# Attention set-up and operand staging: Q/K parts routed through a DRAM scratch with fewer, larger stack DMAs, and start-up loads and memsets reordered behind separate semaphores

A Trainium2 kernel in raw Bass, reviewed for correctness before it was run.

## The reference

~~~python
import numpy as np
import jax
import jax.numpy as jnp
def _softmax(x, axis=-1):
    return jax.nn.softmax(x, axis=axis)
def _gelu(x):
    return jax.nn.gelu(x, approximate=True)
def _silu(x):
    return jax.nn.silu(x)
def _sigmoid(x):
    return jax.nn.sigmoid(x)
def _layernorm(x, axis=-1, eps=1e-05):
    m = jnp.mean(x, axis=axis, keepdims=True)
    v = jnp.var(x, axis=axis, keepdims=True)
    return (x - m) / jnp.sqrt(v + eps)
def _scatter_add(tgt, idx, src, axis=0):
    return tgt.at[idx].add(src)
def _segment_sum(src, seg, n):
    return jax.ops.segment_sum(src, seg, n)
kernel_name = 'mk_seq_preln_d1_jaxref_r8_2e1bd5'
def setup_inputs(seed: int=0):
    np.random.seed(seed)
    _w = jnp.asarray
    def _L0_attn_setup():
        import math
        import jax, jax.numpy as jnp
        import numpy as np
        H = 16
        EPS = 1e-06
        def _rmsnorm(x, w):
            xf = x.astype(jnp.float32)
            y = xf * jax.lax.rsqrt(jnp.mean(xf * xf, axis=-1, keepdims=True) + EPS)
            return (y * w).astype(x.dtype)
        key = jax.random.key(seed)
        ks = jax.random.split(key, 4)
        B, S, D = (4, 192, 256)
        return {'x': jax.random.normal(ks[0], (B, S, D), jnp.float32), 'w_qkv': jax.random.normal(ks[1], (D, 3 * D), jnp.float32) * (1.0 / math.sqrt(D)), 'b_qkv': jnp.zeros((3 * D,), jnp.float32), 'q_ln_w': jnp.ones((D,), jnp.float32), 'k_ln_w': jnp.ones((D,), jnp.float32), 'w_out': jax.random.normal(ks[2], (D, D), jnp.float32) * (1.0 / math.sqrt(D)), 'b_out': jnp.zeros((D,), jnp.float32)}
    _L0_attn_in = _L0_attn_setup()
    def _L0_ffn_setup():
        import jax, jax.numpy as jnp
        import numpy as np
        HIDDEN = 256
        INTER = 688
        LUT_SIZE = 16
        def _ghost_linear(x, idx, lut):
            w = lut[idx]
            return jnp.einsum('bsh,oh->bso', x, w)
        key = jax.random.key(seed)
        k_x, k_lut, k_g, k_u, k_d = jax.random.split(key, 5)
        x = jax.random.normal(k_x, (2, 512, HIDDEN), dtype=jnp.float32)
        lut = jax.random.normal(k_lut, (LUT_SIZE,), dtype=jnp.float32) * 0.02
        gate_idx = jax.random.randint(k_g, (INTER, HIDDEN), 0, LUT_SIZE, dtype=jnp.int32)
        up_idx = jax.random.randint(k_u, (INTER, HIDDEN), 0, LUT_SIZE, dtype=jnp.int32)
        down_idx = jax.random.randint(k_d, (HIDDEN, INTER), 0, LUT_SIZE, dtype=jnp.int32)
        return {'x': x, 'lut': lut, 'gate_idx': gate_idx, 'up_idx': up_idx, 'down_idx': down_idx}
    _L0_ffn_in = _L0_ffn_setup()
    _d = {'L0_attn_x': _L0_attn_in['x'], 'L0_attn_w_qkv': _L0_attn_in['w_qkv'], 'L0_attn_b_qkv': _L0_attn_in['b_qkv'], 'L0_attn_q_ln_w': _L0_attn_in['q_ln_w'], 'L0_attn_k_ln_w': _L0_attn_in['k_ln_w'], 'L0_attn_w_out': _L0_attn_in['w_out'], 'L0_attn_b_out': _L0_attn_in['b_out'], 'L0_ffn_lut': _L0_ffn_in['lut'], 'L0_ffn_gate_idx': _L0_ffn_in['gate_idx'], 'L0_ffn_up_idx': _L0_ffn_in['up_idx'], 'L0_ffn_down_idx': _L0_ffn_in['down_idx']}
    _x0 = _d['L0_attn_x']
    _d['L0_attn_x'] = jax.random.normal(jax.random.fold_in(jax.random.key(seed), 1), (4, 1024, 256), dtype=_x0.dtype)
    del _x0
    return _d
def reference(L0_attn_x, L0_attn_w_qkv, L0_attn_b_qkv, L0_attn_q_ln_w, L0_attn_k_ln_w, L0_attn_w_out, L0_attn_b_out, L0_ffn_lut, L0_ffn_gate_idx, L0_ffn_up_idx, L0_ffn_down_idx):
    def _L0_attn_ref(x, w_qkv, b_qkv, q_ln_w, k_ln_w, w_out, b_out):
        import math
        import jax, jax.numpy as jnp
        import numpy as np
        H = 16
        EPS = 1e-06
        def _rmsnorm(x, w):
            xf = x.astype(jnp.float32)
            y = xf * jax.lax.rsqrt(jnp.mean(xf * xf, axis=-1, keepdims=True) + EPS)
            return (y * w).astype(x.dtype)
        B, S, D = x.shape
        hd = D // H
        scale = 1.0 / math.sqrt(hd)
        qkv = x @ w_qkv + b_qkv
        q, k, v = jnp.split(qkv, 3, axis=-1)
        q = _rmsnorm(q, q_ln_w)
        k = _rmsnorm(k, k_ln_w)
        q = q.reshape(B, S, H, hd).transpose(0, 2, 1, 3)
        k = k.reshape(B, S, H, hd).transpose(0, 2, 1, 3)
        v = v.reshape(B, S, H, hd).transpose(0, 2, 1, 3)
        scores = jnp.einsum('bhqd,bhkd->bhqk', q, k) * scale
        min_val = jnp.finfo(scores.dtype).min
        causal = jnp.tril(jnp.ones((S, S), dtype=bool))
        scores = jnp.where(causal[None, None], scores, min_val)
        probs = jax.nn.softmax(scores, axis=-1)
        out = jnp.einsum('bhqk,bhkd->bhqd', probs, v)
        out = out.transpose(0, 2, 1, 3).reshape(B, S, D)
        return out @ w_out + b_out
    def _L0_ffn_ref(x, lut, gate_idx, up_idx, down_idx):
        import jax, jax.numpy as jnp
        import numpy as np
        HIDDEN = 256
        INTER = 688
        LUT_SIZE = 16
        def _ghost_linear(x, idx, lut):
            w = lut[idx]
            return jnp.einsum('bsh,oh->bso', x, w)
        gate = _ghost_linear(x, gate_idx, lut)
        up = _ghost_linear(x, up_idx, lut)
        h = jax.nn.silu(gate) * up
        return _ghost_linear(h, down_idx, lut)
    x = L0_attn_x
    x = x + _L0_attn_ref(_layernorm(x, axis=-1), L0_attn_w_qkv, L0_attn_b_qkv, L0_attn_q_ln_w, L0_attn_k_ln_w, L0_attn_w_out, L0_attn_b_out)
    x = x + _L0_ffn_ref(_layernorm(x, axis=-1), L0_ffn_lut, L0_ffn_gate_idx, L0_ffn_up_idx, L0_ffn_down_idx)
    return x
_drawn_inputs = setup_inputs
def setup_inputs(seed=0):
    import zlib
    import numpy as np
    out = dict(_drawn_inputs(seed))
    spreads = {'L0_attn_b_qkv': (0.0, 0.1),
     'L0_attn_q_ln_w': (1.0, 0.6),
     'L0_attn_k_ln_w': (1.0, 0.587),
     'L0_attn_b_out': (0.0, 0.1)}
    factors = {}
    for name, (base, spread) in spreads.items():
        noise = np.random.default_rng([zlib.crc32(name.encode()), seed]).standard_normal(out[name].shape)
        drawn = base * np.exp(spread * noise) if base else spread * noise
        out[name] = jnp.asarray(drawn.astype(out[name].dtype))
    for name, factor in factors.items():
        out[name] = (out[name] * factor).astype(out[name].dtype)
    return out
~~~

## The kernel before

This version passed the check below.

Parts that the change does not touch are left out, as marked.

~~~python
from contextlib import ExitStack
import concourse.bass as bass
from concourse import mybir
F32 = mybir.dt.float32
F32R = mybir.dt.float32r
BF16 = mybir.dt.bfloat16
I32 = mybir.dt.int32
ALU = mybir.AluOpType
ACT = mybir.ActivationFunctionType
AX_X = mybir.AxisListType.X
P = 128
BANK = 512
MASKED = -1.0e30
LEAST = -3.0e38
class Tally:
    def __init__(self, eng):
        self.eng, self.seen = eng, {}
    def __call__(self, sem, by=1):
        name = sem.name
        self.seen[name] = (sem, self.seen.get(name, (sem, 0))[1] + by)
        return self.seen[name][1]
    def count(self, sem):
        return self.seen.get(sem.name, (sem, 0))[1]
    def settle(self):
        self.eng.drain()
        for sem, n in self.seen.values():
            self.eng.sem_inc(sem, -n)
        self.seen = {}
def layer_kernel(nc, x, w_qkv, b_qkv, q_ln_w, k_ln_w, w_out, b_out, lut, gate_idx, up_idx, down_idx, out):
    B, S, D = x.shape
    H = 16
    HD = D // H
    INTER = gate_idx.shape[0]
    NLUT = lut.shape[0]
    KD = D // P
    RT = S // P
    GH = 4
    NG = H // GH
    QC = 256
    NQC = S // QC
    NTERM = 6
    Q_PART = [0, 0, 0, 1, 1, 2]
    K_PART = [0, 1, 2, 0, 1, 0]
    KROWS = NTERM * HD
    SROWS = KROWS + 3
    OC = (INTER + P - 1) // P
    OCP = OC * P
    LAST = INTER - (OC - 1) * P
    WCOLS = 2 * KD * OCP + OC * D
    UP0, DOWN0 = KD * OCP, 2 * KD * OCP
    NCH = WCOLS // BANK
    LUTB = NCH // (B - 1)
    assert NCH % (B - 1) == 0 and RT == 8 and KD == 2 and D == 256
    CH = 512
    NCHUNK = B * S // CH
    TC = CH // P
    UNITS = [(qc, kt) for qc in range(NQC) for kt in range(2 * qc + 2)]
    NU = len(UNITS)
    CHUNK_END = {UNITS.index((qc, 2 * qc + 1)): qc for qc in range(NQC)}
# ... lines 60 to 65 left out
    FILLS = [
# ... lines 67 to 76 left out
    NF = len(FILLS) * GH
    FILL_UNITS = 12
    PER = NF // FILL_UNITS
    ORDER = []
# ... lines 81 to 85 left out
    STATS_UNIT = FILL_UNITS
# ... lines 87 to 110 left out
    TAIL = [("C", NG - 1, NQC - 1), ("OT", 3), ("OP", 6), ("OP", 7)]
    with ExitStack() as ctx:
        def sb(name, shape, dt=F32):
            return ctx.enter_context(nc.sbuf_tensor(name, shape, dt))
        def sem(name):
            return ctx.enter_context(nc.semaphore(name))
# ... lines 117 to 154 left out
        with ExitStack() as attention:
            def sba(name, shape, dt=F32):
                return attention.enter_context(nc.sbuf_tensor(name, shape, dt))
            sqj = sba("sqj", [P, 2, D], BF16)
            qkraw = sba("qkraw", [P, 2, 2 * D])
            qkn = sba("qkn", [P, 2 * D])
            parts = sba("parts", [P, 3, 4, S], BF16)
            rest = sba("rest", [P, 2, BANK])
            qs = [sba(f"qs{g}", [P, GH, S], BF16) for g in range(NG)]
            ks = [sba(f"ks{g}", [P, GH, S], BF16) for g in range(NG)]
            vaug = sba("vaug", [P, RT, H, 32])
        whi = sb("whi", [P, WCOLS], F32R)
        wlo = sb("wlo", [P, WCOLS], F32R)
        xTh = sb("xTh", [P, 2, KD, CH], F32R)
        xTl = sb("xTl", [P, 2, KD, CH], F32R)
        hhi = sb("hhi", [P, OC, CH], F32R)
        hlo = sb("hlo", [P, OC, CH], F32R)
        x2_dram = nc.dram_tensor("x2_scratch", (B * S, D), F32, kind="Internal").ap()
        sc = ctx.enter_context(nc.psum_tensor("sc", [P, 2, GH, QC], F32))
        mx = ctx.enter_context(nc.psum_tensor("mx", [P, 2, BANK], F32))
        ov = ctx.enter_context(nc.psum_tensor("ov", [P, BANK], F32))
        ms = ctx.enter_context(nc.psum_tensor("ms", [P, BANK], F32))
        scf = sc[:].rearrange("p a h q -> p (a h q)")
        MISC = [ms[:, :]] + [scf[:, BANK * i:BANK * (i + 1)] for i in range(3)]
        consts_in, x_in = sem("consts_in"), sem("x_in")
        bias_cut_ready, bias_placed, made = sem("bias_cut_ready"), sem("bias_placed"), sem("made")
        dve_made = sem("dve_made")
        idx_in, idx_used = [sem("idx_in0"), sem("idx_in1")], sem("idx_used")
        idx_cast, idx_bank, idx_bank_free = sem("idx_cast"), sem("idx_bank"), sem("idx_bank_free")
        xin_used = sem("xin_used")
        xn_ready, xn_free = sem("xn_ready"), sem("xn_free")
        misc_free = [sem(f"misc_free{i}") for i in range(4)]
        misc_act, misc_dve = sem("misc_act"), sem("misc_dve")
        var_ready, rstd_ready = sem("var_ready"), sem("rstd_ready")
        ss_ready, rs_ready, qkn_ready = sem("ss_ready"), sem("rs_ready"), sem("qkn_ready")
        p1_ready, r1_ready, p2_ready, rest_free = sem("p1_ready"), sem("r1_ready"), sem("p2_ready"), sem("rest_free")
        parts_ready = sem("parts_ready")
        stack_ready = [sem(f"stack_ready{g}") for g in range(NG)]
        stack_free = sem("stack_free")
        fill_ready, fill_free = sem("fill_ready"), sem("fill_free")
        mcut_ready, mcutT_ready = sem("mcut_ready"), sem("mcutT_ready")
        shift_ready = sem("shift_ready")
        sc_ready = sem("sc_ready")
        exp_full, exp_diag, masked = sem("exp_full"), sem("exp_diag"), sem("masked")
        av_done, oT_ready = sem("av_done"), sem("oT_ready")
        xres_in = [sem("xres_in0"), sem("xres_in1")]
        x2_ready = sem("x2_ready")
        x2_stored = [sem("x2_stored0"), sem("x2_stored1")]
        picked_ready, picked_free, lut_done = sem("picked_ready"), sem("picked_free"), sem("lut_done")
        dve_self, pool_self = sem("dve_self"), sem("pool_self")
        f_x2_in = [sem("f_x2_in0"), sem("f_x2_in1")]
        f_x2_used = sem("f_x2_used")
# ... lines 207 to 221 left out
        idx_i = probs[:, :, :, :].rearrange("p a h q -> p a (h q)").bitcast(I32)
        bias_row = attn[0:3, 0:4, :].rearrange("p a d -> p (a d)")
        bias_rest = attn[0:3, 4:8, :].rearrange("p a d -> p (a d)")
        bias_cut = picked[0:3, :, :].bitcast(BF16)
        idx_bf = oT[:, :, :].rearrange("p a q -> p (a q)").bitcast(BF16)
        GB = [scf[:, 0:BANK], scf[:, BANK:2 * BANK]]
        UB = [scf[:, 2 * BANK:3 * BANK], scf[:, 3 * BANK:4 * BANK]]
        YB = [mx[:, 0, :], mx[:, 1, :]]
        TB = [ov[:, :], ms[:, :]]
        block = ctx.enter_context(nc.Block())
        @block.sync
        def _(sp):
            n = Tally(sp)
            sp.dma_start(xin[:, :, :], x_rows[0]).then_inc(x_in, 16)
            sp.dma_start(bias_row[:, 0:3 * D], b_qkv.partition_broadcast(3)).then_inc(consts_in, 16)
            sp.dma_start(bias_row[:, 3 * D:], b_out.partition_broadcast(3)).then_inc(consts_in, 16)
            sp.dma_start(lnw[:, 0:D], q_ln_w.partition_broadcast(P)).then_inc(consts_in, 16)
            sp.dma_start(lnw[:, D:], k_ln_w.partition_broadcast(P)).then_inc(consts_in, 16)
            sp.dma_start(wqkv[:, :, :], w_qkv.rearrange("(k p) n -> p k n", p=P)).then_inc(consts_in, 16)
            sp.dma_start(wout[:, :, :], w_out.rearrange("(k p) n -> p k n", p=P)).then_inc(consts_in, 16)
            sp.dma_start(lut_sb[:, :], lut.partition_broadcast(P)).then_inc(consts_in, 16)
            sp.wait_ge(bias_cut_ready, 1)
            for i in range(3):
                sp.dma_start(bias[i:i + 1, :], bias_cut[i:i + 1, i, :]).then_inc(bias_placed, 16)
            def stack(g):
                p0 = (g % 2) * (GH * HD)
                for dst, half, terms in ((qs[g], g // 2, Q_PART), (ks[g], 2 + g // 2, K_PART)):
                    for h in range(GH):
                        for j, part in enumerate(terms):
                            sp.dma_start(dst[HD * j:HD * (j + 1), h, :],
                                         parts[p0 + HD * h:p0 + HD * (h + 1), part, half, :]
                                         ).then_inc(stack_ready[g], 16)
            def shift(g):
                sp.wait_ge(mcutT_ready, n(mcutT_ready))
                for i in range(3):
                    sp.dma_start(qs[g][KROWS + i:KROWS + i + 1, :, :].rearrange("p h (t n) -> p (h t) n", n=P),
                                 mcutT[32 * i:32 * (i + 1), :]).then_inc(shift_ready, 16)
            sp.sem_inc(stack_free, 1)
            sp.wait_ge(parts_ready, n(parts_ready))
            for g in range(NG - 1):
                stack(g)
            shift(0)
            def body(b, nxt):
                if nxt:
                    sp.wait_ge(xin_used, n(xin_used))
                    sp.dma_start(xin[:, :, :], x_rows[b + 1]).then_inc(x_in, 16)
                sp.wait_ge(stack_free, n(stack_free))
                stack(NG - 1)
                shift(1)
                shift(2)
                if nxt:
                    sp.wait_ge(stack_free, n(stack_free))
                    sp.wait_ge(parts_ready, n(parts_ready))
                    stack(0)
                shift(3)
                if nxt:
                    sp.wait_ge(stack_free, n(stack_free))
                    stack(1)
                    sp.wait_ge(stack_free, n(stack_free))
                    stack(2)
                else:
                    sp.wait_ge(stack_free, n(stack_free, NG - 1))
                r0 = b * S
                for t in range(2):
                    sp.dma_start(xres[:, t, :], x_flat[bass.ds(r0 + t * P, P), :]).then_inc(xres_in[t], 16)
                for t in range(RT):
                    if t == 4 and nxt:
                        shift(0)
                    sp.wait_ge(x2_ready, n(x2_ready))
                    sp.dma_start(x2_dram[bass.ds(r0 + t * P, P), :], x2t[:, t % 2, :]).then_inc(x2_stored[t % 2], 16)
                    if t + 2 < RT:
                        sp.dma_start(xres[:, t % 2, :],
                                     x_flat[bass.ds(r0 + (t + 2) * P, P), :]).then_inc(xres_in[t % 2], 16)
# ... lines 295 to 304 left out
            def ffn_pair(i, more):
                for c in range(2):
# ... lines 307 to 310 left out
                    if more:
                        sp.wait_ge(f_x2_used, n(f_x2_used))
                        sp.dma_start(x2f[:, c], x2_dram[bass.ds(r0 + 2 * CH, CH), :].rearrange("(t p) d -> p t d", p=P)
                                     ).then_inc(f_x2_in[c], 16)
                n.settle()
            with sp.Fori(0, NCHUNK // 2 - 1) as i:
                ffn_pair(i, True)
            ffn_pair(NCHUNK // 2 - 1, False)
        @block.gpsimd
        def _(pool):
            n = Tally(pool)
            nc.gpsimd.memset(ident[:, :], 0.0).then_inc(pool_self, 1)
            pool.wait_ge(pool_self, 1)
            nc.gpsimd.affine_select(out=ident[:, :], in_=ident[:, :], compare_op=ALU.not_equal, fill=1.0, base=0,
                                    pattern=[[-1, P]], channel_multiplier=1).then_inc(pool_self, 1)
            pool.wait_ge(pool_self, 2)
            nc.gpsimd.tensor_copy(identb[:, :], ident[:, :])
            nc.gpsimd.memset(causal[:, :], 0.0).then_inc(pool_self, 1)
            pool.wait_ge(pool_self, 3)
            tri = causal[:, BANK - P:]
            nc.gpsimd.affine_select(out=tri, in_=tri, compare_op=ALU.is_ge, fill=MASKED, base=0,
                                    pattern=[[-1, P]], channel_multiplier=1)
            nc.gpsimd.memset(vaug[:, :, :, :].rearrange("p t h c -> p (t h c)"), 0.0).then_inc(pool_self, 1)
            pool.wait_ge(pool_self, 4)
            nc.gpsimd.memset(vaug[:, :, :, HD:HD + 1], 1.0)
            nc.gpsimd.memset(mfull[:, :], LEAST)
            nc.gpsimd.memset(minus_half[:, :], -0.5)
            nc.gpsimd.memset(wlook[:, :], 0.0)
            nc.gpsimd.memset(tick[:, :], 0.0)
            pool.drain().then_inc(made, 1)
            n.settle()
            def last_part(t):
                pool.wait_ge(p2_ready, n(p2_ready))
                r = rest[:, t % 2, :].rearrange("p (a r) -> p a r", a=4)
                cols = slice(t * P, (t + 1) * P)
                nc.gpsimd.tensor_tensor(parts[:, 2, :, cols], r, parts[:, 1, :, cols],
                                        ALU.subtract).then_inc(rest_free, 1)
                if t == RT - 1:
                    pool.drain().then_inc(parts_ready, 1)
            def roots_of_rows(m):
                pool.wait_ge(var_ready, n(var_ready))
                nc.gpsimd.tensor_tensor(rstd[:, 0:m], var[:, 0:m], minus_half[:, 0:m], ALU.pow).then_inc(rstd_ready, 1)
            def roots_of_qk(t):
                pool.wait_ge(ss_ready, n(ss_ready))
                nc.gpsimd.tensor_scalar(sse[:, t % 2, :], ss[:, t % 2, :], D * 1e-6, None, ALU.add).then_inc(pool_self, 1)
                pool.wait_ge(pool_self, n(pool_self))
                nc.gpsimd.tensor_tensor(rs[:, t % 2, :], sse[:, t % 2, :], minus_half[:, 0:2],
                                        ALU.pow).then_inc(rs_ready, 1)
            pool.sem_inc(pool_self, -4)
            roots_of_rows(RT)
            for kind, t in ORDER:
                if kind == "QK":
                    roots_of_qk(t)
                elif kind == "T":
                    last_part(t)
            n.settle()
            def body(b, nxt):
                jobs = place_jobs(nxt)
                step = 0
                for u in range(NG * NU):
                    l = u % NU
                    if is_diag(l):
                        pool.wait_ge(exp_diag, n(exp_diag))
                        p = probs[:, u % 2, :, 0:P]
                        nc.gpsimd.affine_select(out=p, in_=p, compare_op=ALU.is_ge, fill=0.0, base=0,
                                                pattern=[[0, GH], [1, P]], channel_multiplier=-1).then_inc(masked, 1)
                    for job in jobs[u - 1] if u else []:
                        if job[0] == "T":
                            last_part(job[1])
                        elif job[0] == "QK":
                            roots_of_qk(job[1])
                    if nxt and u == STATS_UNIT + 1:
                        roots_of_rows(RT)
                    if nxt and FILL_UNITS <= l < FILL_UNITS + 6:
                        for _ in range(2):
                            i = step % LUTB
                            pool.wait_ge(picked_ready, n(picked_ready))
                            w = wlook[:, bass.ds((b * LUTB + i) * BANK, BANK)]
                            nc.gpsimd.tensor_tensor(w, w, picked[:, step % 3, :], ALU.add).then_inc(picked_free, 1)
                            step += 1
                n.settle()
            with pool.Fori(0, B - 1) as b:
                body(b, True)
            body(B - 1, False)
            pool.drain().then_inc(lut_done, 1)
            roots_of_rows(TC)
            n.settle()
# ... lines 398 to 403 left out
        def _(act):
            n = Tally(act)
            def x_part(t):
                act.wait_ge(misc_act, n(misc_act))
                k = bank()
                nc.scalar.copy(xnT[:, :, t * P:(t + 1) * P],
                               MISC[k][:, 0:D].rearrange("p (k r) -> p k r", k=KD)).then_inc(misc_free[k], 1)
            def qk_part(t):
                act.wait_ge(misc_act, n(misc_act))
                k = bank()
                nc.scalar.copy(qkraw[:, t % 2, :], MISC[k])
# ... lines 415 to 418 left out
            def t_part(t):
                act.wait_ge(misc_act, n(misc_act))
                k = bank()
                nc.scalar.copy(parts[:, 0, :, t * P:(t + 1) * P],
                               MISC[k].rearrange("p (a r) -> p a r", a=4)).then_inc(p1_ready, 1)
            def second_part(t):
                act.wait_ge(r1_ready, n(r1_ready))
                nc.scalar.copy(parts[:, 1, :, t * P:(t + 1) * P],
                               rest[:, t % 2, :].rearrange("p (a r) -> p a r", a=4)).then_inc(p2_ready, 1)
            turn = [0]
            NB = 4
# ... lines 430 to 435 left out
            IDX = [(src, oc * P, min(P, INTER - oc * P), D) for src in (gate_idx, up_idx) for oc in range(OC)]
            IDX += [(down_idx, hb * P, P, INTER) for hb in range(KD)]
            def load_indices(m):
                src, r0, rows, wide = IDX[m]
                if m >= 2:
                    act.wait_ge(idx_used, n(idx_used))
                act.dma_start(idx_i[0:rows, m % 2, 0:wide], src[r0:r0 + rows, :]).then_inc(idx_in[m % 2], 16)
            load_indices(0)
            load_indices(1)
            act.wait_ge(made, 1)
            for kind, t in ORDER:
                if kind == "X":
                    x_part(t)
                elif kind == "QK":
                    qk_part(t)
                else:
                    t_part(t)
                    second_part(t)
            for m in range(2, len(IDX)):
                load_indices(m)
            n.settle()
            def body(b, nxt):
                nonlocal NB
                NB = 1
                jobs = place_jobs(nxt)
                def out_chunk(u):
                    act.wait_ge(av_done, u + 1)
                    c = u // NU * NQC + CHUNK_END[u % NU]
                    nc.scalar.copy(oT[:, c % 2, :], ov[:, 0:QC]).then_inc(oT_ready, 1)
                def job_part(job):
                    kind = job[0]
                    if kind == "V":
                        act.wait_ge(misc_act, n(misc_act))
                        nc.scalar.copy(vaug[:, job[1], :, 0:HD],
                                       ms[:, 0:D].rearrange("p (h c) -> p h c", h=H)).then_inc(misc_free[0], 1)
                    elif kind == "X":
# ... lines 472 to 476 left out
                    elif kind == "OT":
                        act.wait_ge(misc_act, n(misc_act))
                        nc.scalar.copy(attnT[:, :, :, :].rearrange("p t k r -> p (t k r)"),
                                       ms[:, :]).then_inc(misc_free[0], 1)
                for u in range(NG * NU):
                    l = u % NU
                    if u >= 2:
                        if (l - 2) % NU in CHUNK_END:
                            out_chunk(u - 2)
                        act.wait_ge(av_done, u - 1)
                    n(av_done)
                    act.wait_ge(sc_ready, n(sc_ready))
                    w = width(l)
                    s = sc[:, u % 2, :, 0:w]
# ... lines 491 to 504 left out
            def x_high(c, p):
                act.wait_ge(f_tr_ready, n(f_tr_ready))
                nc.scalar.copy(xTh[:, c, :, 2 * p * P:2 * (p + 1) * P].rearrange("p k (t r) -> p t k r", t=2),
                               TB[p].rearrange("p (t k r) -> p t k r", t=2, k=KD)).then_inc(f_xhi_ready, 1)
            act.wait_ge(lut_done, 1)
            act.wait_ge(stacks_read, 1)
            nc.scalar.copy(whi[:, :], wlook[:, :]).then_inc(f_w_hi, 1)
            for p in range(2):
                x_high(0, p)
            n.settle()
            def ffn_pair(more):
                for c in range(2):
                    for oc in range(OC):
                        act.wait_ge(f_gu_ready, n(f_gu_ready))
                        nc.scalar.activation(silu[:, oc % 2, :], GB[oc % 2], ACT.Silu).then_inc(f_silu_ready, 1)
                        if oc in (2, 4) and (more or c == 0):
                            x_high(1 - c, oc // 2 - 1)
                n.settle()
            with act.Fori(0, NCHUNK // 2 - 1) as i:
                ffn_pair(True)
            ffn_pair(False)
        @block.vector
        def _(dve):
            n = Tally(dve)
            def own():
                nc.vector.engine_nop().then_inc(dve_self, 1)
                dve.wait_ge(dve_self, n(dve_self))
            def signal(s):
                nc.vector.engine_nop().then_inc(s, 1)
            nc.vector.memset(ones3[:, :], 1.0)
            for g in range(NG):
                nc.vector.memset(ks[g][KROWS:SROWS, :, :], 1.0)
            dve.wait_ge(consts_in, 16 * 7)
            dve.wait_ge(made, 1)
            nc.vector.tensor_scalar(lnw[:, 0:D], lnw[:, 0:D], float(D ** 0.5) / float(HD ** 0.5), None, ALU.mult)
            nc.vector.tensor_scalar(lnw[:, D:], lnw[:, D:], float(D ** 0.5), None, ALU.mult)
            nc.vector.tensor_copy(bias_cut[:, 0, :], bias_row[:, :])
            own()
            nc.vector.tensor_tensor(bias_rest[:, :], bias_row[:, :], bias_cut[:, 0, :], ALU.subtract)
            own()
            nc.vector.tensor_copy(bias_cut[:, 1, :], bias_rest[:, :])
            own()
            nc.vector.tensor_tensor(bias_cut[:, 2, :], bias_rest[:, :], bias_cut[:, 1, :],
                                    ALU.subtract).then_inc(bias_cut_ready, 1)
            def row_stats(rows):
                for t, row in enumerate(rows):
                    nc.vector.bn_stats(stats[:, t, :], row)
                own()
                for t in range(len(rows)):
                    nc.vector.bn_aggr(mv[:, t, :], stats[:, t, :])
                own()
                nc.vector.tensor_scalar(var[:, 0:len(rows)], mv[:, 0:len(rows), 1], 1e-5, None, ALU.add).then_inc(var_ready, 1)
            def normed(to, row, t):
                return nc.vector.tensor_scalar(to, row, mv[:, t, 0:1], rstd[:, t:t + 1], ALU.subtract, ALU.mult)
            def batch_stats():
                dve.wait_ge(x_in, n(x_in, 16))
                row_stats([xin[:, t, :] for t in range(RT)])
            def norm_tile(t):
                if t == 0:
                    dve.wait_ge(rstd_ready, n(rstd_ready))
# ... lines 565 to 575 left out
            def t_part(t):
# ... lines 577 to 579 left out
                nc.vector.tensor_tensor(rest[:, t % 2, :].rearrange("p (a r) -> p a r", a=4),
                                        MISC[k].rearrange("p (a r) -> p a r", a=4),
                                        parts[:, 0, :, t * P:(t + 1) * P], ALU.subtract).then_inc(misc_free[k], 1)
                signal(r1_ready)
                if t + 1 < RT:
# ... lines 585 to 598 left out
            def cut_maxima():
# ... lines 600 to 606 left out
                nc.vector.tensor_tensor(mrest[:, 1, :], mrest[:, 0, :], mcut[:, 0, :], ALU.subtract)
                own()
                nc.vector.tensor_copy(mcut[:, 1, :], mrest[:, 1, :])
                own()
                nc.vector.tensor_tensor(mcut[:, 2, :], mrest[:, 1, :], mcut[:, 1, :],
                                        ALU.subtract).then_inc(mcut_ready, 1)
# ... lines 613 to 617 left out
            turn = [0]
            NB = 4
            def bank():
                k = turn[0] % NB
                turn[0] += 1
                return k
            dve.sem_inc(xn_free, 2)
            dve.sem_inc(rest_free, 2)
            batch_stats()
            nc.vector.memset(idxT[:, :], -1.0)
            norm_tile(0)
            for kind, t in ORDER:
                if kind == "X" and t + 1 < RT:
                    norm_tile(t + 1)
                if (kind, t) == ("QK", 0):
                    qk_norm(0)
                if kind == "T":
                    t_part(t)
                else:
                    turn[0] += 1
            n.settle()
            turn[0] = 0
            IDX = []
            for src_col in (0, UP0):
                for oc in range(OC):
                    rows = P if oc < OC - 1 else LAST
                    IDX.append((rows, [(src_col + k * OCP + oc * P, rows, P, k) for k in range(KD)]))
            for hb in range(KD):
                IDX.append((P, [(DOWN0 + oc * D + hb * P, P, P if oc < OC - 1 else LAST, oc) for oc in range(OC)]))
            seq = 0
            for m, (rows, blocks) in enumerate(IDX):
                wide = INTER if m >= 2 * OC else D
                dve.wait_ge(idx_in[m % 2], n(idx_in[m % 2], 16))
                nc.vector.tensor_copy(idx_bf[0:rows, 0:wide], idx_i[0:rows, m % 2, 0:wide]).then_inc(idx_cast, 1)
                if m + 2 < len(IDX):
                    signal(idx_used)
                for col, cols, prt, k in blocks:
                    seq += 1
                    dve.wait_ge(idx_bank, seq)
                    last = nc.vector.tensor_copy(idxT[0:prt, col:col + cols],
                                                 MISC[seq % 2][0:prt, 0:cols // 2].bitcast(BF16))
                    last.then_inc(idx_bank_free, 1)
# ... lines 660 to 662 left out
            NB = 1
# ... lines 664 to 668 left out
            def body(b, nxt):
                jobs = place_jobs(nxt)
                step = 0
                def job_part(job):
# ... lines 673 to 677 left out
                    elif kind == "C":
# ... lines 679 to 683 left out
                        nc.vector.tensor_tensor(
                            attn[:, 2 * qc:2 * qc + 2, g * GH * HD:(g + 1) * GH * HD].rearrange("p t (h c) -> p t h c", h=GH),
                            o[:, :, :, 0:HD], rden[:, :, :].unsqueeze(3).broadcast_to([P, 2, GH, HD]),
                            ALU.mult).then_inc(misc_free[0], 1)
                    elif kind == "OP":
                        t = job[1]
# ... lines 690 to 695 left out
                for u in range(NG * NU):
# ... lines 697 to 712 left out
                    if nxt and FILL_UNITS <= l < FILL_UNITS + 6:
                        for _ in range(2):
                            i, j = step % LUTB, step // LUTB
                            dve.wait_ge(picked_free, n(picked_free))
                            nc.vector.tensor_scalar(picked[:, step % 3, :], idxT[:, bass.ds((b * LUTB + i) * BANK, BANK)],
                                                    float(j), lut_sb[:, j:j + 1], ALU.is_equal,
                                                    ALU.mult).then_inc(picked_ready, 1)
                            step += 1
                for job in jobs[NG * NU - 1] + TAIL:
# ... lines 722 to 750 left out
            dve.wait_ge(f_w_hi, 1)
            nc.vector.tensor_tensor(wlo[:, :], wlook[:, :], whi[:, :].bitcast(F32), ALU.subtract).then_inc(f_w_ready, 1)
            x_low(0, 0)
            x_low(0, 1)
            n.settle()
            def ffn_pair(more):
                for c in range(2):
                    ahead = more or c == 0
                    for oc in range(OC):
# ... lines 760 to 765 left out
                        nc.vector.tensor_tensor(hhi[:, oc, :], silu[:, oc % 2, :], UB[oc % 2],
                                                ALU.mult).then_inc(f_gu_free, 1)
                        own()
                        nc.vector.tensor_tensor(hlo[:, oc, :], hf[:, oc % 2, :], hhi[:, oc, :].bitcast(F32),
# ... lines 770 to 787 left out
        def _(pe):
# ... lines 789 to 793 left out
            NB = 4
# ... lines 795 to 843 left out
            def scores(g, l, u):
# ... lines 845 to 847 left out
                if l == 0:
                    pe.wait_ge(shift_ready, n(shift_ready, 48))
                for h in range(GH):
                    last = nc.tensor.matmul(sc[:, u % 2, h, 0:w], ks[g][0:SROWS, h, kt * P:(kt + 1) * P],
                                            qs[g][0:SROWS, h, q0:q0 + w], start=True, stop=True)
                last.then_inc(sc_ready, 1)
            pe.sem_inc(fill_free, 2)
            for k in range(4):
                pe.sem_inc(misc_free[k], 1)
            pe.wait_ge(made, 1)
            pe.wait_ge(consts_in, 16 * 7)
            pe.wait_ge(bias_placed, 48)
            for kind, t in ORDER:
                {"X": transpose_rows, "QK": qk, "T": transpose_qk}[kind](t)
            for k in range(NB):
                evacuated(k)
            n.settle()
            seq = 0
            for m in range(2 * OC + KD):
                pe.wait_ge(idx_cast, m + 1)
                blocks = KD if m < 2 * OC else OC
                rows = LAST if m < 2 * OC and m % OC == OC - 1 else P
                for kb in range(blocks):
                    cols = LAST if m >= 2 * OC and kb == OC - 1 else P
                    if seq >= 2:
                        pe.wait_ge(idx_bank_free, seq - 1)
                    seq += 1
                    nc.tensor.transpose(MISC[seq % 2][0:cols, 0:rows // 2].bitcast(BF16),
                                        idx_bf[0:rows, kb * P:kb * P + cols], identb[0:rows, 0:rows]).then_inc(idx_bank, 1)
            pe.wait_ge(idx_bank_free, seq)
            pe.wait_ge(stack_ready[0], n(stack_ready[0], 48 * 16))
            for f in range(NF):
                fill(f, 0)
            NB, turn[0] = 1, 0
            transpose_maxima()
            scores(0, 0, 0)
            scores(0, 1, 1)
            n.settle()
            def body(b, nxt):
                jobs = place_jobs(nxt)
                total = NG * NU
                def job_part(job):
                    kind = job[0]
                    if kind == "V":
                        project(job[1], 2 * D, 3 * D, misc_act)
                    elif kind == "X":
                        transpose_rows(job[1])
                    elif kind == "QK":
                        qk(job[1])
                    elif kind == "T":
                        if job[1] == 0:
                            pe.wait_ge(stack_ready[NG - 1], n(stack_ready[NG - 1], 48 * 16))
                        transpose_qk(job[1])
                    elif kind == "N":
                        transpose_maxima()
                    elif kind == "C":
                        _, g, qc = job
                        m = misc_turn(bank())
                        for i in range(2):
                            last = nc.tensor.transpose(m[:, i * P:(i + 1) * P],
                                                       oT[:, (g * NQC + qc) % 2, i * P:(i + 1) * P], ident[:, :])
                        last.then_inc(misc_dve, 1)
                    elif kind == "OT":
                        m = misc_turn(bank())
                        for i in range(2):
                            for k in range(KD):
                                last = nc.tensor.transpose(m[:, (i * KD + k) * P:(i * KD + k + 1) * P],
                                                           attn[:, 2 * job[1] + i, k * P:(k + 1) * P], ident[:, :])
                        last.then_inc(misc_act, 1)
                    elif kind == "OP":
                        m = misc_turn(bank())
                        nc.tensor.matmul(m[:, 0:D], ones3[:, :], bias[:, 3 * D:], start=True, stop=False)
                        for k in range(KD):
                            last = nc.tensor.matmul(m[:, 0:D], attnT[:, job[1] % 2, k, :], wout[:, k, :],
                                                    start=False, stop=k == KD - 1)
                        last.then_inc(misc_dve, 1)
                for u in range(total):
                    g, l = divmod(u, NU)
                    if l < FILL_UNITS and (nxt or g < NG - 1):
                        nextg = (g + 1) % NG
                        if l == 0 and not (nextg == NG - 1 and nxt):
                            pe.wait_ge(stack_ready[nextg], n(stack_ready[nextg], 48 * 16))
                        for f in range(PER * l, PER * (l + 1)):
                            fill(f, nextg)
                    for job in jobs[u]:
                        job_part(job)
                    if is_diag(l):
                        pe.wait_ge(masked, n(masked))
                    else:
                        pe.wait_ge(exp_full, n(exp_full))
                    if u + 2 < total:
                        scores((u + 2) // NU, (u + 2) % NU, u + 2)
                    elif nxt:
                        scores(0, (u + 2) % NU, u + 2)
                    if g == 0 and u < 8:
                        evacuated(0)
                    qc, kt = UNITS[l]
                    if kt == 0 and u > 0:
                        pe.wait_ge(oT_ready, n(oT_ready))
                    w = width(l)
# ... lines 948 to 1014 left out
_INS = ['L0_attn_x', 'L0_attn_w_qkv', 'L0_attn_b_qkv', 'L0_attn_q_ln_w', 'L0_attn_k_ln_w', 'L0_attn_w_out',
        'L0_attn_b_out', 'L0_ffn_lut', 'L0_ffn_gate_idx', 'L0_ffn_up_idx', 'L0_ffn_down_idx']
def kernel(**inputs):
# ... lines 1018 to 1023 left out
    for name in _INS:
        a = _np.ascontiguousarray(inputs[name])
        arrays[f"in_{name}_dram"] = a
        args.append(nc.dram_tensor(f"in_{name}_dram", a.shape, _mybir.dt.from_np(a.dtype), kind="ExternalInput").ap())
    shape = inputs['L0_attn_x'].shape
    args.append(nc.dram_tensor("out_0_dram", shape, _mybir.dt.float32, kind="ExternalOutput").ap())
# ... lines 1030 to 1033 left out
~~~

## The change

The change shortens the kernel's start. Loads are split over `bias_in`, `weights_in` and `consts_in` so that each engine waits only for what it reads, and memsets not needed at once move behind the first batch's projection work. The three bf16 parts of Q and K go to a DRAM scratch in two halves, and each group's stacked operands are then gathered with 12 DMAs in place of 48. The ones rows of `ks` are written as packed pairs through an fp32 view, and only the padding of `idxT` is filled.

~~~diff
--- before.py
+++ after.py
@@ -1,4 +1,5 @@
+import struct
 from contextlib import ExitStack
 import concourse.bass as bass
 from concourse import mybir
 F32 = mybir.dt.float32
@@ -11,8 +12,9 @@
 P = 128
 BANK = 512
 MASKED = -1.0e30
 LEAST = -3.0e38
+TWO_ONES = struct.unpack("<f", struct.pack("<I", 0x3F803F80))[0]
 class Tally:
     def __init__(self, eng):
         self.eng, self.seen = eng, {}
     def __call__(self, sem, by=1):
@@ -168,18 +170,19 @@
         xTh = sb("xTh", [P, 2, KD, CH], F32R)
         xTl = sb("xTl", [P, 2, KD, CH], F32R)
         hhi = sb("hhi", [P, OC, CH], F32R)
         hlo = sb("hlo", [P, OC, CH], F32R)
+        parts_dram = nc.dram_tensor("parts_scratch", (3, 4, P, S), BF16, kind="Internal").ap()
         x2_dram = nc.dram_tensor("x2_scratch", (B * S, D), F32, kind="Internal").ap()
         sc = ctx.enter_context(nc.psum_tensor("sc", [P, 2, GH, QC], F32))
         mx = ctx.enter_context(nc.psum_tensor("mx", [P, 2, BANK], F32))
         ov = ctx.enter_context(nc.psum_tensor("ov", [P, BANK], F32))
         ms = ctx.enter_context(nc.psum_tensor("ms", [P, BANK], F32))
         scf = sc[:].rearrange("p a h q -> p (a h q)")
         MISC = [ms[:, :]] + [scf[:, BANK * i:BANK * (i + 1)] for i in range(3)]
-        consts_in, x_in = sem("consts_in"), sem("x_in")
+        bias_in, consts_in, weights_in, x_in = sem("bias_in"), sem("consts_in"), sem("weights_in"), sem("x_in")
         bias_cut_ready, bias_placed, made = sem("bias_cut_ready"), sem("bias_placed"), sem("made")
-        dve_made = sem("dve_made")
+        vaug_made = sem("vaug_made")
         idx_in, idx_used = [sem("idx_in0"), sem("idx_in1")], sem("idx_used")
         idx_cast, idx_bank, idx_bank_free = sem("idx_cast"), sem("idx_bank"), sem("idx_bank_free")
         xin_used = sem("xin_used")
         xn_ready, xn_free = sem("xn_ready"), sem("xn_free")
@@ -187,9 +190,9 @@
         misc_act, misc_dve = sem("misc_act"), sem("misc_dve")
         var_ready, rstd_ready = sem("var_ready"), sem("rstd_ready")
         ss_ready, rs_ready, qkn_ready = sem("ss_ready"), sem("rs_ready"), sem("qkn_ready")
         p1_ready, r1_ready, p2_ready, rest_free = sem("p1_ready"), sem("r1_ready"), sem("p2_ready"), sem("rest_free")
-        parts_ready = sem("parts_ready")
+        parts_ready, parts_stored = sem("parts_ready"), sem("parts_stored")
         stack_ready = [sem(f"stack_ready{g}") for g in range(NG)]
         stack_free = sem("stack_free")
         fill_ready, fill_free = sem("fill_ready"), sem("fill_free")
         mcut_ready, mcutT_ready = sem("mcut_ready"), sem("mcutT_ready")
@@ -231,34 +234,40 @@
         block = ctx.enter_context(nc.Block())
         @block.sync
         def _(sp):
             n = Tally(sp)
+            sp.dma_start(bias_row[:, 0:3 * D], b_qkv.partition_broadcast(3)).then_inc(bias_in, 16)
+            sp.dma_start(bias_row[:, 3 * D:], b_out.partition_broadcast(3)).then_inc(bias_in, 16)
             sp.dma_start(xin[:, :, :], x_rows[0]).then_inc(x_in, 16)
-            sp.dma_start(bias_row[:, 0:3 * D], b_qkv.partition_broadcast(3)).then_inc(consts_in, 16)
-            sp.dma_start(bias_row[:, 3 * D:], b_out.partition_broadcast(3)).then_inc(consts_in, 16)
-            sp.dma_start(lnw[:, 0:D], q_ln_w.partition_broadcast(P)).then_inc(consts_in, 16)
-            sp.dma_start(lnw[:, D:], k_ln_w.partition_broadcast(P)).then_inc(consts_in, 16)
-            sp.dma_start(wqkv[:, :, :], w_qkv.rearrange("(k p) n -> p k n", p=P)).then_inc(consts_in, 16)
-            sp.dma_start(wout[:, :, :], w_out.rearrange("(k p) n -> p k n", p=P)).then_inc(consts_in, 16)
-            sp.dma_start(lut_sb[:, :], lut.partition_broadcast(P)).then_inc(consts_in, 16)
+            sp.dma_start(wqkv[:, :, :], w_qkv.rearrange("(k p) n -> p k n", p=P)).then_inc(weights_in, 16)
             sp.wait_ge(bias_cut_ready, 1)
             for i in range(3):
                 sp.dma_start(bias[i:i + 1, :], bias_cut[i:i + 1, i, :]).then_inc(bias_placed, 16)
+            sp.dma_start(lnw[:, 0:D], q_ln_w.partition_broadcast(P)).then_inc(consts_in, 16)
+            sp.dma_start(lnw[:, D:], k_ln_w.partition_broadcast(P)).then_inc(consts_in, 16)
+            sp.dma_start(wout[:, :, :], w_out.rearrange("(k p) n -> p k n", p=P)).then_inc(weights_in, 16)
+            sp.dma_start(lut_sb[:, :], lut.partition_broadcast(P)).then_inc(consts_in, 16)
+            def parts_out():
+                for half in range(2):
+                    sp.wait_ge(parts_ready, n(parts_ready))
+                    cols = slice(half * S // 2, (half + 1) * S // 2)
+                    sp.dma_start(parts_dram[:, :, :, cols].rearrange("i a p s -> p i a s"),
+                                 parts[:, :, :, cols]).then_inc(parts_stored, 16)
+                sp.wait_ge(parts_stored, n(parts_stored, 32))
             def stack(g):
                 p0 = (g % 2) * (GH * HD)
                 for dst, half, terms in ((qs[g], g // 2, Q_PART), (ks[g], 2 + g // 2, K_PART)):
-                    for h in range(GH):
-                        for j, part in enumerate(terms):
-                            sp.dma_start(dst[HD * j:HD * (j + 1), h, :],
-                                         parts[p0 + HD * h:p0 + HD * (h + 1), part, half, :]
-                                         ).then_inc(stack_ready[g], 16)
+                    for j, part in enumerate(terms):
+                        sp.dma_start(dst[HD * j:HD * (j + 1), :, :],
+                                     parts_dram[part, half, p0:p0 + GH * HD, :].rearrange("(h d) s -> d h s", h=GH)
+                                     ).then_inc(stack_ready[g], 16)
             def shift(g):
                 sp.wait_ge(mcutT_ready, n(mcutT_ready))
                 for i in range(3):
                     sp.dma_start(qs[g][KROWS + i:KROWS + i + 1, :, :].rearrange("p h (t n) -> p (h t) n", n=P),
                                  mcutT[32 * i:32 * (i + 1), :]).then_inc(shift_ready, 16)
             sp.sem_inc(stack_free, 1)
-            sp.wait_ge(parts_ready, n(parts_ready))
+            parts_out()
             for g in range(NG - 1):
                 stack(g)
             shift(0)
             def body(b, nxt):
@@ -270,9 +279,9 @@
                 shift(1)
                 shift(2)
                 if nxt:
                     sp.wait_ge(stack_free, n(stack_free))
-                    sp.wait_ge(parts_ready, n(parts_ready))
+                    parts_out()
                     stack(0)
                 shift(3)
                 if nxt:
                     sp.wait_ge(stack_free, n(stack_free))
@@ -329,24 +338,18 @@
             pool.wait_ge(pool_self, 3)
             tri = causal[:, BANK - P:]
             nc.gpsimd.affine_select(out=tri, in_=tri, compare_op=ALU.is_ge, fill=MASKED, base=0,
                                     pattern=[[-1, P]], channel_multiplier=1)
-            nc.gpsimd.memset(vaug[:, :, :, :].rearrange("p t h c -> p (t h c)"), 0.0).then_inc(pool_self, 1)
-            pool.wait_ge(pool_self, 4)
-            nc.gpsimd.memset(vaug[:, :, :, HD:HD + 1], 1.0)
-            nc.gpsimd.memset(mfull[:, :], LEAST)
             nc.gpsimd.memset(minus_half[:, :], -0.5)
-            nc.gpsimd.memset(wlook[:, :], 0.0)
             nc.gpsimd.memset(tick[:, :], 0.0)
             pool.drain().then_inc(made, 1)
-            n.settle()
             def last_part(t):
                 pool.wait_ge(p2_ready, n(p2_ready))
                 r = rest[:, t % 2, :].rearrange("p (a r) -> p a r", a=4)
                 cols = slice(t * P, (t + 1) * P)
                 nc.gpsimd.tensor_tensor(parts[:, 2, :, cols], r, parts[:, 1, :, cols],
                                         ALU.subtract).then_inc(rest_free, 1)
-                if t == RT - 1:
+                if t % (RT // 2) == RT // 2 - 1:
                     pool.drain().then_inc(parts_ready, 1)
             def roots_of_rows(m):
                 pool.wait_ge(var_ready, n(var_ready))
                 nc.gpsimd.tensor_tensor(rstd[:, 0:m], var[:, 0:m], minus_half[:, 0:m], ALU.pow).then_inc(rstd_ready, 1)
@@ -355,15 +358,19 @@
                 nc.gpsimd.tensor_scalar(sse[:, t % 2, :], ss[:, t % 2, :], D * 1e-6, None, ALU.add).then_inc(pool_self, 1)
                 pool.wait_ge(pool_self, n(pool_self))
                 nc.gpsimd.tensor_tensor(rs[:, t % 2, :], sse[:, t % 2, :], minus_half[:, 0:2],
                                         ALU.pow).then_inc(rs_ready, 1)
-            pool.sem_inc(pool_self, -4)
+            pool.sem_inc(pool_self, -3)
             roots_of_rows(RT)
             for kind, t in ORDER:
                 if kind == "QK":
                     roots_of_qk(t)
                 elif kind == "T":
                     last_part(t)
+            nc.gpsimd.memset(vaug[:, :, :, :].rearrange("p t h c -> p (t h c)"), 0.0).then_inc(pool_self, 1)
+            pool.wait_ge(pool_self, n(pool_self))
+            nc.gpsimd.memset(vaug[:, :, :, HD:HD + 1], 1.0).then_inc(vaug_made, 1)
+            nc.gpsimd.memset(wlook[:, :], 0.0)
             n.settle()
             def body(b, nxt):
                 jobs = place_jobs(nxt)
                 step = 0
@@ -452,8 +459,9 @@
                     t_part(t)
                     second_part(t)
             for m in range(2, len(IDX)):
                 load_indices(m)
+            act.wait_ge(vaug_made, 1)
             n.settle()
             def body(b, nxt):
                 nonlocal NB
                 NB = 1
@@ -531,14 +539,9 @@
                 dve.wait_ge(dve_self, n(dve_self))
             def signal(s):
                 nc.vector.engine_nop().then_inc(s, 1)
             nc.vector.memset(ones3[:, :], 1.0)
-            for g in range(NG):
-                nc.vector.memset(ks[g][KROWS:SROWS, :, :], 1.0)
-            dve.wait_ge(consts_in, 16 * 7)
-            dve.wait_ge(made, 1)
-            nc.vector.tensor_scalar(lnw[:, 0:D], lnw[:, 0:D], float(D ** 0.5) / float(HD ** 0.5), None, ALU.mult)
-            nc.vector.tensor_scalar(lnw[:, D:], lnw[:, D:], float(D ** 0.5), None, ALU.mult)
+            dve.wait_ge(bias_in, 16 * 2)
             nc.vector.tensor_copy(bias_cut[:, 0, :], bias_row[:, :])
             own()
             nc.vector.tensor_tensor(bias_rest[:, :], bias_row[:, :], bias_cut[:, 0, :], ALU.subtract)
             own()
@@ -623,20 +626,31 @@
                 return k
             dve.sem_inc(xn_free, 2)
             dve.sem_inc(rest_free, 2)
             batch_stats()
-            nc.vector.memset(idxT[:, :], -1.0)
             norm_tile(0)
+            norm_tile(1)
+            dve.wait_ge(consts_in, 16 * 3)
+            nc.vector.tensor_scalar(lnw[:, 0:D], lnw[:, 0:D], float(D ** 0.5) / float(HD ** 0.5), None, ALU.mult)
+            nc.vector.tensor_scalar(lnw[:, D:], lnw[:, D:], float(D ** 0.5), None, ALU.mult)
+            own()
             for kind, t in ORDER:
-                if kind == "X" and t + 1 < RT:
+                if kind == "X" and 0 < t < RT - 1:
                     norm_tile(t + 1)
                 if (kind, t) == ("QK", 0):
                     qk_norm(0)
                 if kind == "T":
                     t_part(t)
                 else:
                     turn[0] += 1
             n.settle()
+            nc.vector.memset(mfull[:, :], LEAST)
+            for g in range(NG):
+                nc.vector.memset(ks[g][KROWS:SROWS, :, :].rearrange("p h s -> p (h s)").bitcast(F32), TWO_ONES)
+            for c in [k * OCP for k in range(2 * KD)]:
+                nc.vector.memset(idxT[:, c + INTER:c + OCP], -1.0)
+            nc.vector.memset(idxT[:, DOWN0 + (OC - 1) * D:], -1.0)
+            own()
             turn[0] = 0
             IDX = []
             for src_col in (0, UP0):
                 for oc in range(OC):
@@ -854,9 +868,9 @@
             pe.sem_inc(fill_free, 2)
             for k in range(4):
                 pe.sem_inc(misc_free[k], 1)
             pe.wait_ge(made, 1)
-            pe.wait_ge(consts_in, 16 * 7)
+            pe.wait_ge(weights_in, 16 * 2)
             pe.wait_ge(bias_placed, 48)
             for kind, t in ORDER:
                 {"X": transpose_rows, "QK": qk, "T": transpose_qk}[kind](t)
             for k in range(NB):
@@ -874,9 +888,9 @@
                     seq += 1
                     nc.tensor.transpose(MISC[seq % 2][0:cols, 0:rows // 2].bitcast(BF16),
                                         idx_bf[0:rows, kb * P:kb * P + cols], identb[0:rows, 0:rows]).then_inc(idx_bank, 1)
             pe.wait_ge(idx_bank_free, seq)
-            pe.wait_ge(stack_ready[0], n(stack_ready[0], 48 * 16))
+            pe.wait_ge(stack_ready[0], n(stack_ready[0], 2 * NTERM * 16))
             for f in range(NF):
                 fill(f, 0)
             NB, turn[0] = 1, 0
             transpose_maxima()
@@ -895,9 +909,9 @@
                     elif kind == "QK":
                         qk(job[1])
                     elif kind == "T":
                         if job[1] == 0:
-                            pe.wait_ge(stack_ready[NG - 1], n(stack_ready[NG - 1], 48 * 16))
+                            pe.wait_ge(stack_ready[NG - 1], n(stack_ready[NG - 1], 2 * NTERM * 16))
                         transpose_qk(job[1])
                     elif kind == "N":
                         transpose_maxima()
                     elif kind == "C":
@@ -925,9 +939,9 @@
                     g, l = divmod(u, NU)
                     if l < FILL_UNITS and (nxt or g < NG - 1):
                         nextg = (g + 1) % NG
                         if l == 0 and not (nextg == NG - 1 and nxt):
-                            pe.wait_ge(stack_ready[nextg], n(stack_ready[nextg], 48 * 16))
+                            pe.wait_ge(stack_ready[nextg], n(stack_ready[nextg], 2 * NTERM * 16))
                         for f in range(PER * l, PER * (l + 1)):
                             fill(f, nextg)
                     for job in jobs[u]:
                         job_part(job)
~~~

## The check

The check is the build for the chip, then a run in the instruction-level simulator with its race detector on. The run must end, and the outputs must be finite and agree with the reference within bounds. The ways it can end:

A. it passes
B. a data race: two accesses to the same memory (SBUF, PSUM or DRAM) that nothing orders, a PSUM bank conflict among them
C. a semaphore race: a wait that different increments can meet, or an increment or clear that is not ordered with a wait and can change what the wait sees
D. deadlock or hang: instructions wait on each other for ever, whether the build finds the cycle, the simulator stops, or the run times out
E. NaN or inf turns up in an output or on the way
F. wrong values: finite, but they differ from the reference by more than the check allows
G. a read of memory that was never written or still holds another tile's data, or an access out of bounds
H. the build refuses the kernel: no space, an operand or instruction that the hardware rules do not allow, or a check of the builder such as low-precision accumulation
I. the chip stops the program with an error

## The review, before the run

**Parts through DRAM (largest change).** ACT writes parts 0 and 1, and GpSimd writes part 2. GpSimd increments `parts_ready` after a drain at t = 3 and t = 7, when `t % (RT // 2) == RT // 2 - 1`. SP waits for 1, stores columns 0:512, waits for 2, stores 512:1024, then waits `n(parts_stored, 32)`. Two DMAs share that semaphore, but only the full 32 is awaited. The Trainium skill's "DMA: Bandwidth & Descriptors" says only the full increment means the data has landed, so the stack reads are ordered.

While the first half is stored, ACT and GpSimd write other columns. The bytes are disjoint, though interleaved. The old code already ran GpSimd reads of `parts[:, 1]` beside ACT writes of the next tile.

**Reuse of `parts` and `parts_dram`.**
- SBUF `parts`: PE waits `stack_ready[NG - 1]` before T(0). Those stack DMAs follow SP's `parts_stored` wait, so the stores have finished reading.
- `parts_dram`: the next `parts_out()` follows `shift(1)` and `shift(2)`. These need maxima from fills that PE ran after `stack_ready[1]` and `stack_ready[2]`.
- Group 0 was awaited earlier. Group 3 is covered by T(0), which precedes `parts_ready`. All old reads are finished.

**Counts.**
- Each stack issues 2 × 6 = 12 DMAs, so 192; all three PE waits use `2 * NTERM * 16`.
- `bias_in` is 2 × 16. `weights_in` is 2 × 16 (`wqkv`, `wout`). `consts_in` is 3 × 16 (two `lnw` halves and `lut`).
- `pool_self` is 3 before `sem_inc(pool_self, -3)`. Eight QK steps and the `vaug` memset then reach 9, which `settle` removes.
- `parts_ready` is 2 per batch on both sides, and the Tally subtracts what it counted.

**Shapes.** `"(h d) s -> d h s"` gives [16, 4, 1024], with row `p0 + 16h + d`, the same mapping as the old per-head slices. The store is [128, 3, 4, 512] on both sides. The middle dims merge to 12 on each side, since `4*P*S` is 4 × `P*S` and `4*S` is 4 × `S`. Both halves cover the whole scratch, so nothing unwritten is read.

**Start-up order.** SP blocks on `bias_cut_ready`. DVE signals it after `bias_in` alone, before it waits for `consts_in`, so there is no cycle. DVE no longer waits for `made`. Data such as `causal` can reach it only after PE work, and PE still waits for `made`.

`norm_tile(0)` and `norm_tile(1)` use the two initial `xn_free` credits. The loop then calls tiles 2 to 7, once each.

**Moved memsets.**
- `vaug`: the zero fill is awaited through `pool_self`, then the ones column signals `vaug_made`. ACT waits for it before any V copy, and PE reads after `evacuated(0)`.
- `wlook`: the drain in `settle` precedes the body's adds.
- `mfull`, `ks` ones and `idxT` padding: `own()` follows, and fills come later through `idx_bank_free`. The `ks` ones sit in partitions 96:99 and the stack DMAs in 0:96, so the two may overlap in time.

**Padding of `idxT`.** The blocks start at 0, 768, 1536 and 2304, and each leaves columns 688:768 unwritten, which are filled. In the down matrix only the last chunk, columns 4352:4608, is partial (48 partitions). It is filled before its copies.

**Packed ones.** 0x3F803F80 is a finite fp32 value, about 1.00194, and its two halves are each bf16 1.0. The row is 4096 contiguous bf16 elements, so the fp32 view divides evenly.

**Least trusted.** The four-dimensional store in `parts_out()` is the weakest place. It relies on the builder accepting or merging the dims, and on the race detector seeing that two interleaved DRAM writes are disjoint. The widening `bitcast(F32)` is the next. Arithmetic is otherwise unchanged.

A 0.80, B 0.06, C 0.02, D 0.03, E 0.01, F 0.02, G 0.01, H 0.05, I 0.00

Forecast: A

## The result

The version passed the check.

## Which parts matter

Each of these was run through the same check:

- the change without its part at lines 249 to 341 (from `for h in range(GH):`) of the kernel before: failed with a data race ("RaceCondition: Single-core race (core 0) / READ(sse) without proper synchronization with prior op WRITE(sse) which is Pool instruction #18, but this READ is only synchronized with Pool instructions through #17. / Prior Instruction I-758 :  PL TensorScalarPtr wait:S[ss_ready]>=1 out=[dt.float32@sse_set:[[4, 128], [1, 2]]] in=[dt.float32@ss_set:[[4, 128], [1, 2]], 0.000256] op0=AluOpType.add reverse0=False op1=AluOpType.bypass reverse1=False apply_transpose=False is_tensor_scalar_addr=False is_scalar_tensor_tensor=False is_tensor_tensor_scan=False negate_s")
- the change without its part at lines 456 to 639 (from `n.settle()`) of the kernel before: deadlocked ("DeadlockException: Deadlock detected! / simulate(): machine quiescent with 29 timeline(s) still parked — deadlock: /   core 0 I-1771: parked on SemWait { wait: SyncWait { sync_type: semaphore, id: 101, ant_name: Some("consts_in"), wait_mode: sem_ge_imm, wait_value: Some(112), wait_reg: None }, receive_overhead_ns: 11 }")

## Why

**Scratch semaphore on GpSimd.** The new start of the GpSimd program raises `pool_self` three times, and `pool.sem_inc(pool_self, -3)` returns it to zero. In `roots_of_qk` the first `pool.wait_ge(pool_self, n(pool_self))` therefore waits for 1, which only the write of `sse` can supply.

The run without the part at lines 249 to 341 decides this. It kept the old `vaug` memset with its fourth increment but subtracted three, so one increment was left over. The wait was met before the `sse` write finished, and the detector reported `READ(sse)` without synchronization against the Pool TensorScalarPtr that writes `sse`. The opposite slip, `-4` against three increments, would subtract one more than the semaphore holds (not run).

**Start-up order between SP and DVE.** In the new SP code, `sp.wait_ge(bias_cut_ready, 1)` stands ahead of all three `consts_in` loads. The new DVE code waits `bias_in` for 32, cuts the bias and signals `bias_cut_ready`. Only after `norm_tile(1)` does it reach `dve.wait_ge(consts_in, 16 * 3)`. So SP's wait for the bias cut can be met.

The run without the part at lines 456 to 639 decides this one. There, DVE's old `dve.wait_ge(consts_in, 16 * 7)` stands ahead of the bias cut, and SP's wait for the bias cut stands ahead of every `consts_in` load. DVE waits for loads that SP has not issued, and SP waits for a signal that DVE has not given. The printed wait value of 112 is that wait, since PE's old wait for 112 had been replaced. Even without the cycle, three loads give only 48. Changing the 112 to 48 in the old place would still deadlock (not run).

**Round trip through DRAM.** `parts_ready` rises after a drain at t = 3 and t = 7. `parts_out()` takes one increment per half and then waits `n(parts_stored, 32)` before any stack read. Two DMAs share `parts_stored`, and only the full total is awaited. Waiting for 16 would not show which store had landed, because either store can supply part of the count (not run).

For reuse, PE waits `stack_ready[NG - 1]` before the first "T" job of the next batch. `parts_ready` comes after the "T" work, so group 3's reads of `parts_dram` are over before it is overwritten. The other groups were awaited before the fills that `shift(1)` and `shift(2)` depend on.

**Stack counts and layout.** Two operands times six terms make 12 DMAs and 192, which all three PE waits use. `"(h d) s -> d h s"` selects row `p0 + 16h + d`, the same row as the old per-head slice. Leaving 48 × 16 in one wait would hang PE (not run).

**Moved fills.** 0x3F803F80 holds bf16 1.0 in each half. The `ks` ones, `mfull` and the `idxT` padding are followed by `own()`, and PE's fills wait for a later `idx_bank_free`. The padding covers columns 688 to 767 of four blocks and the last down chunk. `vaug_made` orders the `vaug` fills before ACT's V copies, and the drain in `n.settle()` separates the `wlook` memset from the adds.

**Not settled.** Each partial run removed a wide part and stopped at its first error. They say nothing separate about the DRAM staging, the 192 counts, the packed ones or the narrow padding. For these the evidence is the pass of the whole and the code.

## On a chip

The pass shows order and values in the simulator; no run shown gives the time saved on a chip by fewer stack DMAs, nor the cost of the DRAM round trip. That the scratch reads see landed data on a chip rests on the code's full-count wait and the Trainium skill's "DMA: Bandwidth & Descriptors".

## The review in hindsight

The forecast was right. The partial runs bear out two of its steps: "`pool_self` is 3 before `sem_inc(pool_self, -3)`", and "DVE signals it after `bias_in` alone, before it waits for `consts_in`, so there is no cycle".

The partial runs do not test its ranking of risks. The review named the store in `parts_out()` as the place of least trust, although it had itself shown that the middle dims merge. The two failures on record came from partial versions that mixed old and new code, in the semaphore rebasing and the start-up order, which it checked correctly in a line or two each.

"Data such as `causal` can reach it only after PE work" was stated as fact, while the lines that use `causal` are not all printed.

## What to carry to other kernels

When an increment is moved across a manual semaphore reset, recount the increments before the reset and change the subtracted number with them: one left over can let the next wait pass early, and in a partial run here it became a race on `sse`. When loads are moved behind a wait on the issuing engine, check that the engine which satisfies that wait does not first need those loads. When one semaphore is split into several, recompute every wait's total from the DMAs that still feed it.
